# Reordering of the sync engine's DMA queue: transposed-probability loads, bounce writes, residual loads and output stores

A Trainium2 kernel in raw Bass, reviewed for correctness before it was run.

## The reference

~~~python
import numpy as np
import jax
import jax.numpy as jnp
def _softmax(x, axis=-1):
    return jax.nn.softmax(x, axis=axis)
def _gelu(x):
    return jax.nn.gelu(x, approximate=True)
def _silu(x):
    return jax.nn.silu(x)
def _sigmoid(x):
    return jax.nn.sigmoid(x)
def _layernorm(x, axis=-1, eps=1e-05):
    m = jnp.mean(x, axis=axis, keepdims=True)
    v = jnp.var(x, axis=axis, keepdims=True)
    return (x - m) / jnp.sqrt(v + eps)
def _scatter_add(tgt, idx, src, axis=0):
    return tgt.at[idx].add(src)
def _segment_sum(src, seg, n):
    return jax.ops.segment_sum(src, seg, n)
kernel_name = 'mk_xattn_seq_d1_seqx_r2_e184a8'
def setup_inputs(seed: int=0):
    np.random.seed(seed)
    _w = jnp.asarray
    def _rec_inputs():
        import jax
        import jax.numpy as jnp
        _rk = jax.random.key(seed)
        x = -0.0001108 + 0.9999 * jax.random.normal(jax.random.fold_in(_rk, 1), (2, 2048, 640), jnp.float32)
        _lenS = 2048 - jax.random.randint(jax.random.fold_in(_rk, 7), (2,), 0, max(1, 2048 // 4) + 1, jnp.int32)
        _lenS2 = 154 - jax.random.randint(jax.random.fold_in(_rk, 8), (2,), 0, max(1, 154 // 4) + 1, jnp.int32)
        _ctx_2048P = jax.random.normal(jax.random.fold_in(_rk, 11), (2, 16, 1024), jnp.float32)
        _ctx_2048c = jax.random.dirichlet(jax.random.fold_in(_rk, 511), 0.3 * jnp.ones((16,), jnp.float32), (2, 154))
        _ctx_2048t = jnp.einsum('bsk,bkd->bsd', _ctx_2048c, _ctx_2048P)
        _ctx_2048t = _ctx_2048t * jax.lax.rsqrt(jnp.mean(jnp.square(_ctx_2048t)) + 1e-12) * 0.953939
        ctx_2048 = -0.000395056 + 1.00006 * (_ctx_2048t + 0.3 * jax.random.normal(jax.random.fold_in(_rk, 611), (2, 154, 1024), jnp.float32))
        return (x, ctx_2048)
    x, ctx_2048 = _rec_inputs()
    def _L0_xattn_setup():
        import jax, jax.numpy as jnp
        import numpy as np
        NUM_HEADS = 20
        TEXT_LEN = 77
        IP_SCALE = 1.0
        def _attend(q, k, v, sm_scale):
            scores = jnp.einsum('bhsd,bhld->bhsl', q, k) * sm_scale
            probs = jax.nn.softmax(scores, axis=-1)
            return jnp.einsum('bhsl,bhld->bhsd', probs, v)
        def _split_heads(x, h):
            b, s, c = x.shape
            return x.reshape(b, s, h, c // h).transpose(0, 2, 1, 3)
        def _merge_heads(x):
            b, h, s, d = x.shape
            return x.transpose(0, 2, 1, 3).reshape(b, s, h * d)
        key = jax.random.key(seed)
        ks = jax.random.split(key, 8)
        B, S, C, CC, L = (8, 2048, 640, 1024, TEXT_LEN + 4)
        sd_q = 1.0 / np.sqrt(C)
        sd_kv = 1.0 / np.sqrt(CC)
        return {'hidden_states': jax.random.normal(ks[0], (B, S, C), jnp.float32), 'encoder_hidden_states': jax.random.normal(ks[1], (B, L, CC), jnp.float32), 'Wq': jax.random.normal(ks[2], (C, C), jnp.float32) * sd_q, 'Wk': jax.random.normal(ks[3], (C, CC), jnp.float32) * sd_kv, 'Wv': jax.random.normal(ks[4], (C, CC), jnp.float32) * sd_kv, 'Wk_ip': jax.random.normal(ks[5], (C, CC), jnp.float32) * sd_kv, 'Wv_ip': jax.random.normal(ks[6], (C, CC), jnp.float32) * sd_kv, 'Wo': jax.random.normal(ks[7], (C, C), jnp.float32) * sd_q, 'bo': jnp.zeros((C,), jnp.float32)}
    _L0_xattn_all = _L0_xattn_setup()
    _L0_xattn_in = {k: v for k, v in _L0_xattn_all.items() if k in ('Wq', 'Wk', 'Wv', 'Wk_ip', 'Wv_ip', 'Wo', 'bo')}
    del _L0_xattn_all
    return {'x': x, 'ctx_2048': ctx_2048, 'L0_xattn_Wq': _L0_xattn_in['Wq'], 'L0_xattn_Wk': _L0_xattn_in['Wk'], 'L0_xattn_Wv': _L0_xattn_in['Wv'], 'L0_xattn_Wk_ip': _L0_xattn_in['Wk_ip'], 'L0_xattn_Wv_ip': _L0_xattn_in['Wv_ip'], 'L0_xattn_Wo': _L0_xattn_in['Wo'], 'L0_xattn_bo': _L0_xattn_in['bo']}
def reference(x, ctx_2048, L0_xattn_Wq, L0_xattn_Wk, L0_xattn_Wv, L0_xattn_Wk_ip, L0_xattn_Wv_ip, L0_xattn_Wo, L0_xattn_bo):
    import jax
    import jax.numpy as jnp
    def _L0_xattn_ref(hidden_states, encoder_hidden_states, Wq, Wk, Wv, Wk_ip, Wv_ip, Wo, bo):
        import jax, jax.numpy as jnp
        import numpy as np
        NUM_HEADS = 20
        TEXT_LEN = 77
        IP_SCALE = 1.0
        def _attend(q, k, v, sm_scale):
            scores = jnp.einsum('bhsd,bhld->bhsl', q, k) * sm_scale
            probs = jax.nn.softmax(scores, axis=-1)
            return jnp.einsum('bhsl,bhld->bhsd', probs, v)
        def _split_heads(x, h):
            b, s, c = x.shape
            return x.reshape(b, s, h, c // h).transpose(0, 2, 1, 3)
        def _merge_heads(x):
            b, h, s, d = x.shape
            return x.transpose(0, 2, 1, 3).reshape(b, s, h * d)
        residual = hidden_states
        B, S, C = hidden_states.shape
        H = NUM_HEADS
        D = C // H
        sm_scale = 1.0 / jnp.sqrt(jnp.asarray(D, hidden_states.dtype))
        text = encoder_hidden_states[:, :TEXT_LEN, :]
        ip = encoder_hidden_states[:, TEXT_LEN:, :]
        q = _split_heads(hidden_states @ Wq.T, H)
        k = _split_heads(text @ Wk.T, H)
        v = _split_heads(text @ Wv.T, H)
        out_text = _merge_heads(_attend(q, k, v, sm_scale))
        k_ip = _split_heads(ip @ Wk_ip.T, H)
        v_ip = _split_heads(ip @ Wv_ip.T, H)
        out_ip = _merge_heads(_attend(q, k_ip, v_ip, sm_scale))
        out = out_text + IP_SCALE * out_ip
        out = out @ Wo.T + bo
        return out + residual
    x = _L0_xattn_ref(x, ctx_2048, L0_xattn_Wq, L0_xattn_Wk, L0_xattn_Wv, L0_xattn_Wk_ip, L0_xattn_Wv_ip, L0_xattn_Wo, L0_xattn_bo)
    return x
_drawn_inputs = setup_inputs
def setup_inputs(seed=0):
    import zlib
    import numpy as np
    out = dict(_drawn_inputs(seed))
    spreads = {'L0_xattn_bo': (0.0, 0.1)}
    factors = {}
    for name, (base, spread) in spreads.items():
        noise = np.random.default_rng([zlib.crc32(name.encode()), seed]).standard_normal(out[name].shape)
        drawn = base * np.exp(spread * noise) if base else spread * noise
        out[name] = jnp.asarray(drawn.astype(out[name].dtype))
    for name, factor in factors.items():
        out[name] = (out[name] * factor).astype(out[name].dtype)
    return out
~~~

## The kernel before

This version passed the check below.

~~~python
from contextlib import ExitStack
import numpy as np
import concourse.bass as bass
from concourse import mybir
ACT = mybir.ActivationFunctionType
ALU = mybir.AluOpType
AXIS = mybir.AxisListType
F32 = mybir.dt.float32
F32R = mybir.dt.float32r
P = 128
BATCHES, SEQ, C, CTX_C = 2, 2048, 640, 1024
HEADS, KEYS, BRANCHES = 20, 77, 2
D = C // HEADS
SCALE = float(np.float32(1.0) / np.sqrt(np.float32(D)))
GROUP = P // D
GROUPS = C // P
CTX_CHUNKS = CTX_C // P
N = 256
SUB = N // P
TILES = BATCHES * SEQ // N
STEPS = TILES // BATCHES
UNITS = TILES * GROUPS
BLK = BRANCHES * KEYS
BLOCKS = P // D
MAIN = BLOCKS * D
REST = BLK - MAIN
KEY_BLOCKS = BLOCKS + 1
ROWS = GROUP * SUB * BLK
VALUES = 2 * BATCHES
PASSES = 3
STEPS_OF_PRODUCT = PASSES * GROUPS
OUT_LAG = 9
VALUE_LAG = 4
Q_AHEAD = 2
DIRECT = 3
WARM_UP = 5
PIECES = [(0, 1), (1, 2), (2, 4), (4, 6), (6, 8)]
DMA = 16
class Unit:
    def __init__(self, t, c):
        carry, c = divmod(c, GROUPS * BATCHES)
        self.t, self.c = t + carry, c
        self.batch, self.g = divmod(c, GROUPS)
        self.slot = c % 2
        self.fixed = isinstance(self.t, int)
    def plus(self, k):
        return Unit(self.t, self.c + k)
    def tile_plus(self, k):
        return Unit(self.t, self.c - self.g + k * GROUPS)
    def number(self, scale=1, plus=0):
        return self.t * (GROUPS * BATCHES * scale) + (self.c * scale + plus)
    def tile(self, scale=1, plus=0):
        return self.t * (BATCHES * scale) + (self.batch * scale + plus)
    def uses_of_slot(self, scale=1):
        return self.t * (GROUPS * BATCHES // 2 * scale) + (self.c // 2 + 1) * scale
    def exists(self):
        return not self.fixed or 0 <= self.t < STEPS
def wait(eng, sem, value):
    if not isinstance(value, int) or value > 0:
        eng.wait_ge(sem, value)
def build(nc, x_d, ctx_d, wq_d, wk_d, wv_d, wo_d, bo_d, out_d):
    with ExitStack() as stack:
        def sbuf(name, shape, dt=F32, scope=stack):
            return scope.enter_context(nc.sbuf_tensor(name, shape, dt))
        def psum(name):
            return stack.enter_context(nc.psum_tensor(name, [P, 512], F32))
        def sem(name):
            return stack.enter_context(nc.semaphore(name))
        wq_hi = sbuf("wq_hi", [P, GROUPS, C], F32R)
        wo_hi = sbuf("wo_hi", [P, GROUPS, C], F32R)
        with ExitStack() as raw:
            wq_raw = sbuf("wq_raw", [P, GROUPS, C], scope=raw)
            wo_raw = sbuf("wo_raw", [P, GROUPS, C], scope=raw)
        wq_lo = sbuf("wq_lo", [P, GROUPS, C], F32R)
        wo_lo = sbuf("wo_lo", [P, GROUPS, C], F32R)
        keys = sbuf("keys", [P, GROUPS, BATCHES, BRANCHES, KEYS])
        v = sbuf("v", [P, GROUPS, VALUES, P])
        v_chan = sbuf("v_chan", [P, GROUPS, BATCHES, BRANCHES * P])
        bo = sbuf("bo", [P, GROUPS])
        ident = sbuf("ident", [P, P])
        x_raw = sbuf("x_raw", [P, GROUPS, N])
        x_hi = sbuf("x_hi", [P, BATCHES, GROUPS, N], F32R)
        x_lo = sbuf("x_lo", [P, BATCHES, GROUPS, N], F32R)
        q = sbuf("q", [P, 2, N])
        row_neg = sbuf("row_neg", [P, GROUP, SUB * BRANCHES])
        row_sum = sbuf("row_sum", [P, GROUP, SUB * BRANCHES])
        row_inv = sbuf("row_inv", [P, 2, GROUP * SUB, BRANCHES])
        probs = sbuf("probs", [P, 2, ROWS + BRANCHES * D])
        turned = sbuf("turned", [P, 2, KEY_BLOCKS, GROUP * SUB, D])
        p_main = sbuf("p_main", [P, 2, BLOCKS, GROUP, SUB, D])
        p_last = sbuf("p_last", [P, 2, BLOCKS, GROUP, SUB, D])
        bounce_d = nc.dram_tensor("bounce_d", (GROUPS, P, KEY_BLOCKS, GROUP * SUB * D), F32, kind="Internal").ap()
        with ExitStack() as before:
            stage = [sbuf(f"stage{i}", [P, CTX_CHUNKS * C], scope=before) for i in range(BRANCHES)]
            ctx = sbuf("ctx", [P, BRANCHES, CTX_CHUNKS, BATCHES, KEYS], scope=before)
        attn_hi = sbuf("attn_hi", [P, BATCHES, GROUPS, N], F32R)
        attn_lo = sbuf("attn_lo", [P, BATCHES, GROUPS, N], F32R)
        res = sbuf("res", [P, GROUPS, N])
        y = sbuf("y", [P, 2, N])
        q_ps = psum("q_ps")
        x_ps = psum("x_ps")
        s_ps = stack.enter_context(nc.psum_tensor("s_ps", [P, GROUP, 512], F32))
        b_ps = [s_ps[:, 0, :], s_ps[:, 1, :]]
        a_ps = [s_ps[:, 2, :], s_ps[:, 3, :]]
        pv_ps = psum("pv_ps")
        v_ps = psum("v_ps")
        x_loaded = sem("x_loaded")
        wq_loaded, wo_loaded = sem("wq_loaded"), sem("wo_loaded")
        bo_loaded = sem("bo_loaded")
        ctx_loaded = [[sem(f"ctx_loaded{br}_{n}") for n in range(len(PIECES))] for br in range(BRANCHES)]
        wk_loaded = [[sem(f"wk_loaded{br}_{n}") for n in range(len(PIECES))] for br in range(BRANCHES)]
        wv_loaded = [[sem(f"wv_loaded{br}_{n}") for n in range(len(PIECES))] for br in range(BRANCHES)]
        wq_hi_done, wq_lo_done = sem("wq_hi_done"), sem("wq_lo_done")
        wo_hi_done, wo_lo_done = sem("wo_hi_done"), sem("wo_lo_done")
        consts = sem("consts")
        k_acc = sem("k_acc")
        k_done = sem("k_done")
        v_acc = sem("v_acc")
        v_kept = [sem(f"v_kept{n}") for n in range(2)]
        v_turned = sem("v_turned")
        v_done = sem("v_done")
        padded = sem("padded")
        x_hi_done, x_lo_done = sem("x_hi_done"), sem("x_lo_done")
        q_acc = sem("q_acc")
        q_done = sem("q_done")
        s_ready = sem("s_ready")
        max_done = sem("max_done")
        direct_done = sem("direct_done")
        sub_done, exp_done = sem("sub_done"), sem("exp_done")
        sum_done, inv_done = sem("sum_done"), sem("inv_done")
        p_done = sem("p_done")
        p_turned = sem("p_turned")
        bounced = [sem(f"bounced{n}") for n in range(2)]
        p_loaded = [sem(f"p_loaded{n}") for n in range(2)]
        pv_ready = [sem(f"pv_ready{n}") for n in range(2)]
        out_ready = sem("out_ready")
        y_done = sem("y_done")
        y_added = sem("y_added")
        last_added = sem("last_added")
        attn_hi_done, attn_lo_done = sem("attn_hi_done"), sem("attn_lo_done")
        res_loaded = [sem(f"res_loaded{m}") for m in range(GROUPS)]
        stored = sem("stored")
        K_ITEMS = BRANCHES * GROUPS
        k_banks = [a_ps, b_ps]
        v_banks = [pv_ps, v_ps]
        turn_banks = [x_ps, pv_ps, v_ps]
        def rows_of(j):
            return slice(j * D, (j + 1) * D)
        def group_cols(g):
            return slice(g // 2 * BATCHES * KEYS, (g // 2 + 1) * BATCHES * KEYS)
        def probs_of(u):
            return probs[:, u.slot, 0:ROWS].rearrange("p (j s n) -> p j s n", j=GROUP, s=SUB)
        def heads_of(half):
            return (slice(0, DIRECT), slice(DIRECT, GROUP))[half]
        LAST = Unit(STEPS - 1, GROUPS)
        last_out = [x_ps, s_ps[:, 0, :], s_ps[:, 1, :], s_ps[:, 2, :], s_ps[:, 3, :], q_ps]
        LAST_CHUNKS = [LAST.plus(m) for m in range(-1, GROUPS)]
        def last_place(c):
            return x_raw[:, c.g, :] if c.number() >= LAST.number() else res[:, c.g, :]
        block = stack.enter_context(nc.Block())
        def stages(emit, first=0):
            def pair(t, first=0):
                for c in range(first, GROUPS * BATCHES):
                    emit(Unit(t, c))
            pair(0, first)
            with emit.engine.Fori(1, STEPS - 1) as t:
                pair(t)
            pair(STEPS - 1)
        @block.sync
        def _(sp):
            def pieces(weights, br, loaded, parts=range(len(PIECES)), with_ctx=False):
                w = stage[br][:].rearrange("p (k c) -> p k c", k=CTX_CHUNKS)
                for n in parts:
                    first, end = PIECES[n]
                    if with_ctx:
                        sp.dma_start(ctx[:, br, first:end], ctx_d[:, br, first:end]).then_inc(ctx_loaded[br][n], DMA)
                    sp.dma_start(w[:, first:end], weights[br, :, first:end]).then_inc(loaded[br][n], DMA)
            pieces(wk_d, 0, wk_loaded, with_ctx=True)
            pieces(wk_d, 1, wk_loaded, with_ctx=True)
            sp.wait_ge(k_acc, 1)
            pieces(wv_d, 0, wv_loaded, range(3))
            sp.dma_start(wq_raw[:], wq_d).then_inc(wq_loaded, DMA)
            pieces(wv_d, 0, wv_loaded, range(3, 4))
            sp.dma_start(x_raw[:], x_d[0, 0]).then_inc(x_loaded, DMA)
            pieces(wv_d, 0, wv_loaded, range(4, len(PIECES)))
            sp.dma_start(bo[:], bo_d).then_inc(bo_loaded, DMA)
            sp.wait_ge(k_acc, 2)
            pieces(wv_d, 1, wv_loaded)
            sp.wait_ge(x_lo_done, 1)
            sp.dma_start(x_raw[:], x_d[0, 1]).then_inc(x_loaded, DMA)
            sp.dma_start(wo_raw[:], wo_d).then_inc(wo_loaded, DMA)
            def store(c):
                wait(sp, y_added, c.number(1, 1))
                sp.dma_start(out_d.rearrange("s b p g n -> (s b) p g n")[c.tile(), :, c.g, :],
                             res[:, c.g, :]).then_inc(stored, DMA)
            def load_residual(c):
                wait(sp, stored, c.number(DMA, (1 - GROUPS) * DMA))
                if c.fixed and c.number() == 0:
                    sp.wait_ge(v_acc, BRANCHES)
                sp.dma_start(res[:, c.g, :], x_d[c.t, c.batch, :, c.g, :]).then_inc(res_loaded[c.g], DMA)
            def bounce(u):
                wait(sp, p_turned, u.number(2, 2))
                sp.dma_start(bounce_d[u.g].rearrange("p b n -> p (b n)"),
                             turned[:, u.slot].rearrange("p b q k -> p (b q k)")).then_inc(bounced[u.slot], DMA)
            def load_turned(u):
                uses = u.uses_of_slot(DMA)
                if u.fixed and u.number() == 0:
                    sp.wait_ge(padded, 3)
                wait(sp, pv_ready[u.slot], uses)
                wait(sp, bounced[u.slot], uses)
                for b in range(BLOCKS):
                    sp.dma_start(p_main[rows_of(b), u.slot].rearrange("k a j s n -> k a (j s n)"),
                                 bounce_d[u.g, :, b].rearrange("(a k) n -> k a n", a=BLOCKS)
                                 ).then_inc(p_loaded[u.slot], DMA)
                sp.dma_start(p_last[0:REST, u.slot].rearrange("k a j s n -> k a (j s n)"),
                             bounce_d[u.g, :, BLOCKS].rearrange("(a k) n -> k a n", a=BLOCKS)[0:REST]
                             ).then_inc(p_loaded[u.slot], DMA)
            def emit(u):
                ahead, old, new = u.tile_plus(2), u.plus(-OUT_LAG - 1), u.plus(GROUPS - OUT_LAG - 2)
                if u.plus(-1).exists():
                    bounce(u.plus(-1))
                if u.plus(-2).exists():
                    load_turned(u.plus(-2))
                if new.exists() and not (new.fixed and new.number() >= LAST.number()):
                    load_residual(new)
                if old.exists():
                    store(old)
                if u.g == 2 and ahead.exists():
                    wait(sp, x_lo_done, u.tile(1, 2))
                    sp.dma_start(x_raw[:], x_d[ahead.t, ahead.batch]).then_inc(x_loaded, DMA)
            emit.engine = sp
            stages(emit)
            final = LAST.plus(GROUPS - 1)
            load_residual(LAST.plus(-1))
            bounce(final)
            for u in (final.plus(-1), final):
                load_turned(u)
            for m in range(-5, -1):
                store(LAST.plus(m))
            for n, c in enumerate(LAST_CHUNKS):
                sp.wait_ge(last_added, n + 1)
                sp.dma_start(out_d[c.t, c.batch, :, c.g, :], last_place(c)).then_inc(stored, DMA)
            sp.wait_ge(stored, TILES * GROUPS * DMA)
        @block.gpsimd
        def _(pool):
            nc.gpsimd.memset(ident[:], 0.0).then_inc(consts, 1)
            pool.wait_ge(consts, 1)
            nc.gpsimd.affine_select(out=ident[:], in_=ident[:], compare_op=ALU.not_equal, fill=1.0, base=0,
                                    pattern=[[-1, P]], channel_multiplier=1).then_inc(consts, 1)
            nc.gpsimd.memset(v_chan[:, :, :, BLK:], 0.0).then_inc(padded, 1)
            nc.gpsimd.memset(probs[:, :, ROWS:], 0.0).then_inc(padded, 1)
            nc.gpsimd.memset(p_last[:], 0.0).then_inc(padded, 1)
            def split_x(u):
                wait(pool, x_hi_done, u.tile(1, 1))
                nc.gpsimd.tensor_tensor(x_lo[:, u.batch], x_raw[:], x_hi[:, u.batch].bitcast(F32),
                                        ALU.subtract).then_inc(x_lo_done, 1)
            def normalise(u):
                wait(pool, inv_done, u.number(1, 1))
                rows = probs_of(u).rearrange("p j s n -> p (j s) n")
                for br, keys in enumerate((slice(0, KEYS), slice(KEYS, BLK))):
                    size = keys.stop - keys.start
                    nc.gpsimd.tensor_tensor(rows[:, :, keys], rows[:, :, keys], row_inv[:, u.slot, :, br].unsqueeze(2)
                                            .broadcast_to([P, GROUP * SUB, size]), ALU.mult).then_inc(p_done, 1)
            def add_residual(c):
                wait(pool, y_done, c.number(1, 1))
                wait(pool, res_loaded[c.g], c.tile(DMA, DMA))
                nc.gpsimd.tensor_tensor(res[:, c.g, :], y[:, c.slot, :], res[:, c.g, :], ALU.add).then_inc(y_added, 1)
            def emit(u):
                ahead, last, chunk = u.tile_plus(1), u.plus(-1), u.plus(-OUT_LAG - 1)
                if last.exists():
                    normalise(last)
                if chunk.exists():
                    add_residual(chunk)
                if u.g == 1 and ahead.exists() and not (u.fixed and u.number() == 1):
                    split_x(ahead)
            split_x(Unit(0, 0))
            split_x(Unit(0, GROUPS))
            emit.engine = pool
            stages(emit)
            normalise(LAST.plus(GROUPS - 1))
            for m in range(-5, -1):
                add_residual(LAST.plus(m))
        @block.scalar
        def _(act):
            def keep_q(u):
                wait(act, q_acc, u.number(1, 1))
                nc.scalar.activation(q[:, u.slot, :], q_ps[:, 0:N], ACT.Copy).then_inc(q_done, 1)
            def exp_direct(u, heads):
                if heads[0] == 0:
                    wait(act, max_done, u.number(2, 1))
                for j in heads:
                    rows = probs_of(u)[:, j].rearrange("p s n -> p (s n)")
                    for i in range(SUB * BRANCHES):
                        cols = slice(i * KEYS, (i + 1) * KEYS)
                        done = nc.scalar.activation(rows[:, cols], s_ps[:, j, cols], ACT.Exp,
                                                    bias=row_neg[:, j, i:i + 1], accum_out=row_sum[:, j, i:i + 1])
                if heads[-1] == DIRECT - 1:
                    done.then_inc(direct_done, 1)
            def exp(u):
                wait(act, sub_done, u.number(1, 1))
                rows = probs_of(u)[:, heads_of(1)]
                nc.scalar.activation(rows, rows, ACT.Exp).then_inc(exp_done, 1)
            def exps(u):
                exp_direct(u, range(0, 2))
                exp(u)
                exp_direct(u, range(2, DIRECT))
            def split_x(u):
                wait(act, x_loaded, u.tile(DMA, DMA))
                wait(act, q_acc, u.number(1, -GROUPS))
                nc.scalar.activation(x_hi[:, u.batch], x_raw[:], ACT.Copy).then_inc(x_hi_done, 1)
            def add_bias(c):
                wait(act, out_ready, c.number(1, 1))
                wait(act, y_added, c.number(1, -1))
                nc.scalar.activation(y[:, c.slot, :], x_ps[:, 0:N], ACT.Identity, bias=bo[:, c.g:c.g + 1]).then_inc(y_done, 1)
            def attn_high(u):
                wait(act, pv_ready[u.slot], u.plus(2).uses_of_slot(DMA))
                nc.scalar.activation(attn_hi[:, u.batch, u.g, :], pv_ps[:, 0:N], ACT.Copy).then_inc(attn_hi_done, 1)
            def emit(u):
                ahead, nxt = u.tile_plus(2), u.plus(Q_AHEAD)
                chunk = u.plus(-OUT_LAG)
                exps(u)
                if u.plus(-VALUE_LAG).exists():
                    attn_high(u.plus(-VALUE_LAG))
                if nxt.exists():
                    keep_q(nxt)
                if chunk.exists():
                    add_bias(chunk)
                if u.g == GROUPS - 1 and ahead.exists():
                    split_x(ahead)
            def weight_high(hi, raw, loaded, done):
                act.wait_ge(loaded, DMA)
                nc.scalar.activation(hi, raw, ACT.Copy).then_inc(done, 1)
            def keep_keys(item):
                br, g = divmod(item, GROUPS)
                act.wait_ge(k_acc, br + 1)
                nc.scalar.activation(keys[:, g, :, br, :],
                                     k_banks[br][g % 2][:, group_cols(g)].rearrange("p (b n) -> p b n", b=BATCHES),
                                     ACT.Copy, scale=SCALE).then_inc(k_done, 1)
            def keep_v(br):
                act.wait_ge(v_acc, br + 1)
                nc.scalar.activation(v_chan[:, 0::2, :, br * KEYS:(br + 1) * KEYS],
                                     v_banks[0][:, 0:3 * BATCHES * KEYS].rearrange("p (g b n) -> p g b n", g=3, b=BATCHES),
                                     ACT.Copy).then_inc(v_kept[0], 1)
            def place_v(g):
                act.wait_ge(v_turned, g + 1)
                nc.scalar.activation(v[:, g], turn_banks[g % 3][:].rearrange("p (i c) -> p i c", i=VALUES),
                                     ACT.Copy).then_inc(v_done, 1)
            act.wait_ge(consts, 2)
            for item in range(K_ITEMS):
                keep_keys(item)
            weight_high(wq_hi[:], wq_raw[:], wq_loaded, wq_hi_done)
            split_x(Unit(0, 0))
            keep_v(0)
            keep_q(Unit(0, 0))
            exps(Unit(0, 0))
            keep_q(Unit(0, 1))
            split_x(Unit(0, GROUPS))
            for k in range(3):
                weight_high(wo_hi[:, k], wo_raw[:, k], wo_loaded, wo_hi_done)
            keep_v(1)
            exps(Unit(0, 1))
            keep_q(Unit(0, 2))
            for g in range(GROUPS):
                place_v(g)
            keep_q(Unit(0, 3))
            for k in range(3, GROUPS):
                weight_high(wo_hi[:, k], wo_raw[:, k], wo_loaded, wo_hi_done)
            act.wait_ge(bo_loaded, DMA)
            emit.engine = act
            stages(emit, 2)
            final = LAST.plus(GROUPS - 1)
            add_bias(LAST.plus(-4))
            attn_high(final.plus(-3))
            add_bias(LAST.plus(-3))
            attn_high(final.plus(-2))
            add_bias(LAST.plus(-2))
            attn_high(final.plus(-1))
            attn_high(final)
        @block.vector
        def _(dve):
            dve.wait_ge(consts, 2)
            def weight_low(hi, raw, lo, hi_done, count, done):
                dve.wait_ge(hi_done, count)
                nc.vector.tensor_tensor(lo, raw, hi.bitcast(F32), ALU.subtract).then_inc(done, 1)
            def by_row(scores):
                return scores.rearrange("p j (q n) -> p j q n", n=KEYS)
            def find_max(u, half):
                if half == 0:
                    wait(dve, s_ready, u.number(1, 1))
                nc.vector.tensor_reduce(row_neg[:, heads_of(half)], by_row(s_ps[:, heads_of(half), 0:SUB * BLK]),
                                        AXIS.X, ALU.max, negate=True).then_inc(max_done, 1)
            def take_max(u):
                wait(dve, max_done, u.number(2, 2))
                heads = heads_of(1)
                nc.vector.tensor_tensor(by_row(probs_of(u)[:, heads].rearrange("p j s n -> p j (s n)")),
                                        by_row(s_ps[:, heads, 0:SUB * BLK]),
                                        row_neg[:, heads].unsqueeze(3).broadcast_to([P, GROUP - DIRECT, SUB * BRANCHES, KEYS]),
                                        ALU.add).then_inc(sub_done, 1)
            def turn(u, part):
                wait(dve, p_done, u.number(BRANCHES, part + 1))
                if part == 0:
                    wait(dve, bounced[u.slot], u.plus(-2).uses_of_slot(DMA))
                first, end = ((0, 2), (2, KEY_BLOCKS))[part]
                rows = probs[:, u.slot, first * D:first * D + ROWS].rearrange("p (q n) -> p q n", n=BLK)
                nc.vector.transpose(turned[:, u.slot, first:end],
                                    rows[:, :, 0:(end - first) * D].rearrange("p q (b k) -> p b q k", k=D)
                                    ).then_inc(p_turned, 1)
            def invert(u):
                wait(dve, exp_done, u.number(1, 1))
                nc.vector.tensor_reduce(row_sum[:, heads_of(1)],
                                        by_row(probs_of(u)[:, heads_of(1)].rearrange("p j s n -> p j (s n)")),
                                        AXIS.X, ALU.add).then_inc(sum_done, 1)
                wait(dve, sum_done, u.number(1, 1))
                wait(dve, direct_done, u.number(1, 1))
                nc.vector.reciprocal(row_inv[:, u.slot].rearrange("p (j s) r -> p j (s r)", j=GROUP), row_sum[:]).then_inc(inv_done, 1)
            def attn_low(u):
                wait(dve, attn_hi_done, u.number(1, 1))
                nc.vector.tensor_tensor(attn_lo[:, u.batch, u.g, :], pv_ps[:, 0:N],
                                        attn_hi[:, u.batch, u.g, :].bitcast(F32), ALU.subtract).then_inc(attn_lo_done, 1)
            def finish_last(n):
                c = LAST_CHUNKS[n]
                dve.wait_ge(out_ready, c.number(1, 1))
                if c.number() < LAST.number():
                    dve.wait_ge(res_loaded[c.g], c.tile(DMA, DMA))
                nc.vector.scalar_tensor_tensor(out=last_place(c), in0=last_out[n][:, 0:N], scalar=bo[:, c.g:c.g + 1],
                                               in1=last_place(c), op0=ALU.add, op1=ALU.add).then_inc(last_added, 1)
            def emit(u):
                for half in range(2):
                    find_max(u, half)
                take_max(u)
                if u.plus(-1).exists():
                    for part in range(BRANCHES):
                        turn(u.plus(-1), part)
                invert(u)
                if u.plus(-VALUE_LAG).exists():
                    attn_low(u.plus(-VALUE_LAG))
            def low_weights(first, end):
                for k in range(first, end):
                    weight_low(wo_hi[:, k], wo_raw[:, k], wo_lo[:, k], wo_hi_done, k + 1, wo_lo_done)
            def keep_v(br):
                dve.wait_ge(v_acc, br + 1)
                nc.vector.tensor_copy(v_chan[:, 1::2, :, br * KEYS:(br + 1) * KEYS],
                                      v_banks[1][:, 0:2 * BATCHES * KEYS].rearrange("p (g b n) -> p g b n", g=2, b=BATCHES)
                                      ).then_inc(v_kept[1], 1)
            weight_low(wq_hi[:], wq_raw[:], wq_lo[:], wq_hi_done, 1, wq_lo_done)
            keep_v(0)
            emit(Unit(0, 0))
            low_weights(0, 3)
            keep_v(1)
            emit(Unit(0, 1))
            low_weights(3, GROUPS)
            dve.wait_ge(bo_loaded, DMA)
            emit.engine = dve
            stages(emit, 2)
            final = LAST.plus(GROUPS - 1)
            for part in range(BRANCHES):
                turn(final, part)
            for m in (-3, -2):
                attn_low(final.plus(m))
            finish_last(0)
            attn_low(final.plus(-1))
            attn_low(final)
            for n in range(1, len(LAST_CHUNKS)):
                finish_last(n)
        @block.tensor
        def _(pe):
            LAST_CHUNK = PASSES * (GROUPS - 1)
            def product_step(n, out, hi, lo, moving_hi, moving_lo):
                kind, k = divmod(n, GROUPS - 1) if n < LAST_CHUNK else (n - LAST_CHUNK, GROUPS - 1)
                return nc.tensor.matmul(out, (lo if kind == 1 else hi)(k), (moving_lo if kind == 2 else moving_hi)(k),
                                        start=(n == 0), stop=(n == STEPS_OF_PRODUCT - 1), skip_group_check=True)
            def project_q(u, first=0, end=STEPS_OF_PRODUCT):
                if not u.exists():
                    return
                cols = slice(u.g * P, (u.g + 1) * P)
                if first == 0:
                    if u.g == 0:
                        wait(pe, x_lo_done, u.tile(1, 1))
                    wait(pe, q_done, u.number())
                for n in range(first, end):
                    done = product_step(n, q_ps[:, 0:N], lambda k: wq_hi[:, k, cols], lambda k: wq_lo[:, k, cols],
                                        lambda k: x_hi[:, u.batch, k, :], lambda k: x_lo[:, u.batch, k, :])
                if end == STEPS_OF_PRODUCT:
                    done.then_inc(q_acc, 1)
            def scores(u):
                wait(pe, q_done, u.number(1, 1))
                wait(pe, direct_done, u.number())
                wait(pe, sub_done, u.number())
                for s in range(SUB):
                    for j in range(GROUP):
                        done = nc.tensor.matmul(s_ps[:, j, s * BLK:(s + 1) * BLK],
                                                q[rows_of(j), u.slot, s * P:(s + 1) * P],
                                                keys[rows_of(j), u.g, u.batch].rearrange("p r n -> p (r n)"),
                                                start=True, stop=True, skip_group_check=True)
                done.then_inc(s_ready, 1)
            def weigh_values(u):
                wait(pe, p_loaded[u.slot], u.uses_of_slot(KEY_BLOCKS * DMA))
                wait(pe, attn_lo_done, u.number())
                for part, p in enumerate((p_main, p_last)):
                    for j in range(GROUP):
                        done = nc.tensor.matmul(pv_ps[rows_of(j), 0:N].rearrange("c (s a k) -> c a s k", s=SUB, a=BLOCKS),
                                                v[:, u.g, part * BATCHES + u.batch, rows_of(j)], p[:, u.slot, :, j],
                                                start=(part == 0), stop=(part == 1), skip_group_check=True)
                done.then_inc(pv_ready[u.slot], DMA)
            def project_out(c, first=0, end=STEPS_OF_PRODUCT):
                if first == 0:
                    wait(pe, y_done, c.number())
                out_chunk(c, x_ps, first, end)
            def out_chunk(c, bank, first=0, end=STEPS_OF_PRODUCT):
                cols = slice(c.g * P, (c.g + 1) * P)
                for n in range(first, end):
                    if c.g == 0 and n == 0:
                        wait(pe, attn_hi_done, c.number(1, GROUPS - 1))
                    if c.g == 0 and n == 2 * (GROUPS - 1):
                        wait(pe, attn_lo_done, c.number(1, GROUPS - 1))
                    if c.g == 0 and n == LAST_CHUNK:
                        wait(pe, attn_hi_done, c.number(1, GROUPS))
                    if c.g == 0 and n == STEPS_OF_PRODUCT - 1:
                        wait(pe, attn_lo_done, c.number(1, GROUPS))
                    done = product_step(n, bank[:, 0:N], lambda k: wo_hi[:, k, cols], lambda k: wo_lo[:, k, cols],
                                        lambda k: attn_hi[:, c.batch, k, :], lambda k: attn_lo[:, c.batch, k, :])
                if end == STEPS_OF_PRODUCT:
                    done.then_inc(out_ready, 1)
            def end_last_tiles():
                final = LAST.plus(GROUPS - 1)
                chunks = [(bank[:, 0:N], slice(m * P, (m + 1) * P)) for m, bank in enumerate(last_out[1:])]
                def grow(k, some=chunks):
                    pe.wait_ge(attn_hi_done, LAST.number(1, k + 1))
                    for out, cols in some:
                        for w in (wo_hi, wo_lo):
                            nc.tensor.matmul(out, w[:, k, cols], attn_hi[:, LAST.batch, k, :],
                                             start=(k == 0 and w is wo_hi), stop=False, skip_group_check=True)
                    pe.wait_ge(attn_lo_done, LAST.number(1, k + 1))
                    for out, cols in some:
                        done = nc.tensor.matmul(out, wo_hi[:, k, cols], attn_lo[:, LAST.batch, k, :], start=False,
                                                stop=(k == GROUPS - 1), skip_group_check=True)
                    if k == GROUPS - 1:
                        done.then_inc(out_ready, 1)
                project_out(LAST.plus(-4))
                weigh_values(final.plus(-3))
                project_out(LAST.plus(-3))
                weigh_values(final.plus(-2))
                project_out(LAST.plus(-2))
                pe.wait_ge(y_done, LAST.number(1, -1))
                out_chunk(LAST_CHUNKS[0], x_ps)
                pe.wait_ge(direct_done, UNITS)
                pe.wait_ge(sub_done, UNITS)
                grow(0)
                grow(1)
                weigh_values(final.plus(-1))
                grow(2)
                grow(3)
                weigh_values(final)
                for chunk in chunks:
                    grow(GROUPS - 1, [chunk])
            def emit(u):
                chunk = u.plus(-OUT_LAG)
                scores(u)
                if u.plus(-VALUE_LAG).exists():
                    weigh_values(u.plus(-VALUE_LAG))
                if u.plus(Q_AHEAD).exists():
                    project_q(u.plus(Q_AHEAD))
                if chunk.exists():
                    project_out(chunk)
                if u.fixed and u.number() == OUT_LAG - 1:
                    pe.wait_ge(wo_lo_done, GROUPS)
            def project_ctx(banks, weights_loaded, br, chunks, done_sem):
                w = stage[br][:].rearrange("p (k c) -> p k c", k=CTX_CHUNKS)
                for k in chunks:
                    for n, (first, _) in enumerate(PIECES):
                        if k == first:
                            pe.wait_ge(ctx_loaded[br][n], DMA)
                            pe.wait_ge(weights_loaded[br][n], DMA)
                    for g in range(GROUPS):
                        done = nc.tensor.matmul(banks[g % 2][:, group_cols(g)], w[:, k, g * P:(g + 1) * P],
                                                ctx[:, br, k].rearrange("p b n -> p (b n)"), start=(k == 0 and g < 2),
                                                stop=(k == CTX_CHUNKS - 1), skip_group_check=True)
                    if k == CTX_CHUNKS - 1:
                        done.then_inc(done_sem, 1)
            def turn_v(g):
                if g == 0:
                    pe.wait_ge(padded, 1)
                    for n in range(2):
                        pe.wait_ge(v_kept[n], BRANCHES)
                if g >= 3:
                    pe.wait_ge(v_done, g - 2)
                bank = turn_banks[g % 3]
                for b in range(BATCHES):
                    nc.tensor.transpose(bank[:, b * P:(b + 1) * P],
                                        v_chan[:, g, b, 0:P], ident[:])
                for b in range(BATCHES):
                    done = nc.tensor.transpose(bank[:, (BATCHES + b) * P:(BATCHES + b + 1) * P],
                                               v_chan[:, g, b, P:], ident[:])
                done.then_inc(v_turned, 1)
            pe.wait_ge(consts, 2)
            for _ in range(WARM_UP):
                done = nc.tensor.matmul(x_ps[:, 0:P], ident[:], ident[:], start=True, stop=True)
            for n in range(2):
                done = nc.tensor.matmul(x_ps[:, 0:P], ident[:], ident[:], start=True, stop=True)
                done.then_inc(pv_ready[n], DMA)
            for br in range(BRANCHES):
                project_ctx(k_banks[br], wk_loaded, br, range(CTX_CHUNKS), k_acc)
            project_ctx(v_banks, wv_loaded, 0, range(CTX_CHUNKS), v_acc)
            pe.wait_ge(k_done, K_ITEMS)
            first = Unit(0, 0)
            def project_ip_values(first_chunk, end):
                project_ctx(v_banks, wv_loaded, 1, range(first_chunk, end), v_acc)
            for n in range(2):
                pe.wait_ge(v_kept[n], 1)
            project_ip_values(0, 2)
            pe.wait_ge(wq_lo_done, 1)
            project_q(first)
            project_ip_values(2, 3)
            scores(first)
            project_ip_values(3, 5)
            project_q(first.plus(1))
            project_ip_values(5, CTX_CHUNKS)
            scores(first.plus(1))
            project_q(first.plus(2))
            for g in range(GROUPS):
                turn_v(g)
            project_q(first.plus(3))
            pe.wait_ge(v_done, GROUPS)
            emit.engine = pe
            stages(emit, 2)
            end_last_tiles()
def kernel(x, ctx_2048, L0_xattn_Wq, L0_xattn_Wk, L0_xattn_Wv, L0_xattn_Wk_ip, L0_xattn_Wv_ip, L0_xattn_Wo, L0_xattn_bo):
    import concourse.bacc as bacc
    from concourse.bass_utils import run_bass_kernel_spmd
    def chunked(w):
        w = np.asarray(w)
        return np.ascontiguousarray(w.T.reshape(w.shape[1] // P, P, w.shape[0]).transpose(1, 0, 2))
    x = np.asarray(x)
    ctx = np.asarray(ctx_2048)
    arrays = {
        "x_in": np.ascontiguousarray(x.reshape(BATCHES, STEPS, N, GROUPS, P).transpose(1, 0, 4, 3, 2)),
        "ctx_in": np.ascontiguousarray(ctx.reshape(BATCHES, BRANCHES, KEYS, CTX_CHUNKS, P).transpose(4, 1, 3, 0, 2)),
        "wq_in": chunked(L0_xattn_Wq),
        "wk_in": np.stack([chunked(L0_xattn_Wk), chunked(L0_xattn_Wk_ip)]),
        "wv_in": np.stack([chunked(L0_xattn_Wv), chunked(L0_xattn_Wv_ip)]),
        "wo_in": chunked(L0_xattn_Wo),
        "bo_in": np.ascontiguousarray(np.asarray(L0_xattn_bo).reshape(GROUPS, P).T),
    }
    nc = bacc.Bacc("TRN2", target_bir_lowering=False, num_devices=1)
    args = [nc.dram_tensor(name, a.shape, mybir.dt.from_np(a.dtype), kind="ExternalInput").ap()
            for name, a in arrays.items()]
    out = nc.dram_tensor("y_out", (STEPS, BATCHES, P, GROUPS, N), F32, kind="ExternalOutput").ap()
    build(nc, *args, out)
    y = run_bass_kernel_spmd(nc, [arrays], core_ids=[0]).results[0]["y_out"]
    return np.ascontiguousarray(y.transpose(1, 0, 4, 3, 2)).reshape(BATCHES, SEQ, C)
~~~

## The change

The sync engine's per-unit work is rescheduled so that blocking waits hold up less of its queue. `load_turned` takes a list of blocks: three blocks of unit u-2 are issued before the engine waits for unit u-1's transposed probabilities, and the other two after its bounce write. The output store now goes ahead of the residual load. In the tail, the last residual load follows the last probability loads, so the critical probabilities go out first.

~~~diff
--- before.py
+++ after.py
@@ -201,41 +201,42 @@
             def bounce(u):
                 wait(sp, p_turned, u.number(2, 2))
                 sp.dma_start(bounce_d[u.g].rearrange("p b n -> p (b n)"),
                              turned[:, u.slot].rearrange("p b q k -> p (b q k)")).then_inc(bounced[u.slot], DMA)
-            def load_turned(u):
+            def load_turned(u, blocks):
                 uses = u.uses_of_slot(DMA)
-                if u.fixed and u.number() == 0:
-                    sp.wait_ge(padded, 3)
-                wait(sp, pv_ready[u.slot], uses)
-                wait(sp, bounced[u.slot], uses)
-                for b in range(BLOCKS):
-                    sp.dma_start(p_main[rows_of(b), u.slot].rearrange("k a j s n -> k a (j s n)"),
-                                 bounce_d[u.g, :, b].rearrange("(a k) n -> k a n", a=BLOCKS)
+                if blocks[0] == 0:
+                    if u.fixed and u.number() == 0:
+                        sp.wait_ge(padded, 3)
+                    wait(sp, pv_ready[u.slot], uses)
+                    wait(sp, bounced[u.slot], uses)
+                for b in blocks:
+                    to = p_main[rows_of(b), u.slot] if b < BLOCKS else p_last[0:REST, u.slot]
+                    sp.dma_start(to.rearrange("k a j s n -> k a (j s n)"),
+                                 bounce_d[u.g, :, b].rearrange("(a k) n -> k a n", a=BLOCKS)[0:min(D, BLK - b * D)]
                                  ).then_inc(p_loaded[u.slot], DMA)
-                sp.dma_start(p_last[0:REST, u.slot].rearrange("k a j s n -> k a (j s n)"),
-                             bounce_d[u.g, :, BLOCKS].rearrange("(a k) n -> k a n", a=BLOCKS)[0:REST]
-                             ).then_inc(p_loaded[u.slot], DMA)
             def emit(u):
                 ahead, old, new = u.tile_plus(2), u.plus(-OUT_LAG - 1), u.plus(GROUPS - OUT_LAG - 2)
+                if u.plus(-2).exists():
+                    load_turned(u.plus(-2), range(0, 3))
                 if u.plus(-1).exists():
                     bounce(u.plus(-1))
                 if u.plus(-2).exists():
-                    load_turned(u.plus(-2))
+                    load_turned(u.plus(-2), range(3, KEY_BLOCKS))
+                if old.exists():
+                    store(old)
                 if new.exists() and not (new.fixed and new.number() >= LAST.number()):
                     load_residual(new)
-                if old.exists():
-                    store(old)
                 if u.g == 2 and ahead.exists():
                     wait(sp, x_lo_done, u.tile(1, 2))
                     sp.dma_start(x_raw[:], x_d[ahead.t, ahead.batch]).then_inc(x_loaded, DMA)
             emit.engine = sp
             stages(emit)
             final = LAST.plus(GROUPS - 1)
-            load_residual(LAST.plus(-1))
             bounce(final)
             for u in (final.plus(-1), final):
-                load_turned(u)
+                load_turned(u, range(KEY_BLOCKS))
+            load_residual(LAST.plus(-1))
             for m in range(-5, -1):
                 store(LAST.plus(m))
             for n, c in enumerate(LAST_CHUNKS):
                 sp.wait_ge(last_added, n + 1)
~~~

## The check

The check is the build for the chip, then a run in the instruction-level simulator with its race detector on. The run must end, and the outputs must be finite and agree with the reference within bounds. The ways it can end:

A. it passes
B. a data race: two accesses to the same memory (SBUF, PSUM or DRAM) that nothing orders, a PSUM bank conflict among them
C. a semaphore race: a wait that different increments can meet, or an increment or clear that is not ordered with a wait and can change what the wait sees
D. deadlock or hang: instructions wait on each other for ever, whether the build finds the cycle, the simulator stops, or the run times out
E. NaN or inf turns up in an output or on the way
F. wrong values: finite, but they differ from the reference by more than the check allows
G. a read of memory that was never written or still holds another tile's data, or an access out of bounds
H. the build refuses the kernel: no space, an operand or instruction that the hardware rules do not allow, or a check of the builder such as low-precision accumulation
I. the chip stops the program with an error

## The review, before the run

All edits are on the SP queue. In `emit(u)` the order is now: loads of u-2 (blocks 0–2), bounce of u-1, loads of u-2 (blocks 3–4), store of chunk u-10, residual load of chunk u-6, then x.

**`stored` and `res` (least trusted).**
- `load_residual(c)` overwrites `res[:, c.g, :]`, whose previous occupant is chunk c-5. Its only guard against the outgoing store is `wait(sp, stored, c.number(DMA, (1 - GROUPS) * DMA))`, a count of 16·(c-4). With c = u-6 this is 16·(u-10), meant to say that stores 0..u-11 have landed.
- Before the change, the wait ran ahead of `store(old)`. Exactly u-10 stores had been issued, so the count could be reached only when all of them were complete.
- Now store u-10 is issued first, so up to 16·(u-9) increments can arrive against a wait for 16·(u-10).
- Take u = 11. Store 0 was issued at u = 10, and store 1 is issued at u = 11. SP then waits for `stored >= 16` before loading residual 5 over `res[:, 0, :]`, which store 0 reads.
- A mix of increments from both stores can satisfy that wait while store 0 may still be reading.
- Sharing the SP queue does not help. The Trainium skill's page on DMA says completion is not FIFO per issuing engine, and that two DMAs in flight on one semaphore can fill each other's count.
- Nothing else proves store u-11 complete. `y_added` for chunk u-10 comes from Pool, which waits on `y_done` and `res_loaded`, never on `stored`.
- The pattern recurs in every later unit through the end of the staged schedule.
- The other DMA semaphores avoid this. `res_loaded` has one semaphore per group, `bounced` and `p_loaded` one per slot, and the context pieces one each.

**Tail residual load.** `load_residual(LAST.plus(-1))` waits for LAST-5 stores. Exactly LAST-5 have been issued (chunks 0..LAST-6), and stores LAST-5 to LAST-2 come after it. This wait is unambiguous. The final wait on `stored` covers every store.

**`p_loaded` and `p_main`/`p_last`.**
- Five DMAs per unit are still issued across the two calls. PE waits for `u.uses_of_slot(KEY_BLOCKS * DMA)`, which is all five.
- The second call has no wait of its own, but it follows the first call's `pv_ready` and `bounced` waits in SP order.
- The `padded` wait still precedes the first load.

**`bounced` and `bounce_d`.**
- The wait for u-2 is on its own slot's semaphore. Bounce u-1 uses the other slot, and turn(u) cannot overwrite `turned` before u-2's bounce lands.
- `bounce_d` is reused every five units. Bounce u-1 overwrites u-6, and SP has already seen `pv_ready` for weigh u-6, which needed all of that unit's loads.

**Shapes.** `min(D, BLK - b * D)` gives 32 for b = 0..3, and 154-128 = 26 = `REST` for b = 4. The slice falls on k after the rearrange, as before.

**Deadlock.**
- The early loads of u-2 wait for weigh u-4. PE issues it after scores(u) and before anything that needs bounce u-1.
- Store u-10 waits on Pool's `add_residual` for u-10, whose residual was loaded at SP's emit(u-4).
- In the tail, `finish_last(0)` waits for the moved residual load. That load sits behind `load_turned(final)`, which needs weigh final-2. The DVE work for that weigh precedes `finish_last(0)`, so there is no cycle.

**Numerics, space, operands.** The arithmetic and allocations are untouched. A simulator that happens to finish the stores in order would produce right values, so the fault shows up as an ordering report.

The detector could name the semaphore or the resulting overlap on `res`. The ambiguous wait is the root and should be reported first.

Chances: A 12%, B 9%, C 73%, D 2%, E 0.5%, F 1.5%, G 1%, H 0.5%, I 0.5%.

Forecast: C

## The result

The version failed with a semaphore race.

~~~text
SemaphoreRace: SP (I-4350) waits for semaphore $177 stored >= 16, which can be met by SP (I-209) (incremented it to 16) and also by SP (I-240) (incremented it to 32): on hardware the wait may pass after either.
~~~

## The repair

A later version passed the same check. Against the failing version:

~~~diff
--- before.py
+++ after.py
@@ -222,10 +222,10 @@
                     bounce(u.plus(-1))
                 if u.plus(-2).exists():
                     load_turned(u.plus(-2), range(3, KEY_BLOCKS))
+                if new.exists() and not (new.fixed and new.number() >= LAST.number()):
+                    load_residual(new)
                 if old.exists():
                     store(old)
-                if new.exists() and not (new.fixed and new.number() >= LAST.number()):
-                    load_residual(new)
                 if u.g == 2 and ahead.exists():
                     wait(sp, x_lo_done, u.tile(1, 2))
                     sp.dma_start(x_raw[:], x_d[ahead.t, ahead.batch]).then_inc(x_loaded, DMA)
~~~

## Why

**The fault.** One semaphore, `stored`, counts every output store. `load_residual(c)` uses it to prove that the previous occupant of its slot in `res` has gone out: `wait(sp, stored, c.number(DMA, (1 - GROUPS) * DMA))`. With `GROUPS` = 5 and `DMA` = 16 the value is 16·(c-4), one store's worth for each of chunks 0 to c-5. Chunk c-5 is the one that used `res[:, c.g, :]` before.

In `emit(u)`, `new` is chunk u-6 and `old` is chunk u-10, so the wait is for 16·(u-10). That means stores 0 to u-11 have landed.

Before the change, `load_residual(new)` came ahead of `store(old)`. At the wait, exactly u-10 stores had been issued. The count could reach 16·(u-10) only when all of them were complete.

The change puts `store(old)` first. At the wait, u-9 stores have been issued and can raise the count to 16·(u-9), one store more than the wait asks for. Completions of the newest store can stand in for those of an older one.

**The message.** Unit 10 is the first with an `old` chunk, chunk 0, and its residual wait is for 0. At unit 11, the second body of the loop's first trip (t = 1, c = 1):
- SP issues store 1, with store 0 possibly still in flight;
- SP then waits for 16·(11-10) = 16 before it loads residual 5 over `res[:, 0, :]`.

The formula gives 16 only for chunk 5, and only stores increment `stored`. So the two increments in the message, to 16 and to 32, are those of the first two stores, chunks 0 and 1. The tool says that the wait can be met by either. The same arithmetic holds at every unit from 11 to 79, 69 waits in all.

No other wait orders store u-11 before the load. `store` waits on `y_added`, and Pool's `add_residual` waits on `y_done` and `res_loaded`, never on `stored`.

**The repair.** It moves the two `load_residual(new)` lines back ahead of `store(old)`. The wait again meets exactly u-10 issued stores, so it can pass only when all of them have landed. This cures the fault: the residual load is then truly behind the store that reads its slot.

**What has nothing to do with it.** The repair keeps the rest of the change, and that version passed: the two-part `load_turned`, the early loads of blocks 0 to 2, and the tail's `load_residual(LAST.plus(-1))` moved behind the last probability loads. The tail wait is exact. `LAST` is unit 75, the wait is for 16·70, and stores 0 to 69 are the 70 issued by then.

**Not settled.** The run stopped at the semaphore report, so it does not show whether an overlap on `res` would have been reported next, or whether any value would have come out wrong. Another possible cure, one store semaphore per group as `res_loaded` has, would keep the store first, and the final wait on `stored` would have to change with it; not run.

## On a chip

The Trainium skill's page on DMA says that two DMAs in flight on one semaphore can fill each other's count and that nothing orders DMAs across the 16 engines, so the wait can pass while store 0 is still in flight; if residual 5 then overwrote part of `res[:, 0, :]` before store 0 had read it, wrong values would go out. How likely this is here is not shown: store and load both go out from SP, and the same page says that descriptors of one queue on one engine start in order, and that when a later one completes an earlier one has finished reading. That may narrow the window, or close it for partitions that store and load put on the same engine. No run on a chip is shown.

## The review in hindsight

The review was right, and the tool's message matches its worked case. The step that decided it was to count the increments already issued at the wait: "Now store u-10 is issued first, so up to 16·(u-9) increments can arrive against a wait for 16·(u-10)." It then put real numbers in, u = 11, a wait for 16, and stores 0 and 1 both able to meet it.

It also ruled out the two things that might have excused the swap. The shared SP queue does not rescue the count, and `y_added` does not imply that a store has landed.

Separating this wait from the moved tail load mattered too. It found the tail wait exact, and the repaired version keeps that move and passes.

## What to carry to other kernels

When a DMA that increments a shared semaphore is moved across a wait on it, count again how many increments can have been issued by the time of the wait. If more are possible than the wait asks for, a later DMA may satisfy it in place of the one it was meant for. Two DMAs from the same engine need not complete in order, so queue order does not rescue the count. Two mends to consider are to keep the wait where the issued total equals the awaited value, or to give each in-flight buffer its own semaphore; count again after either.
